# A change to a kernel

A Trainium2 kernel in Tile. Each change is traced through the code before it is run; then its result is given, and at the end why.

## The inputs

From the reference program:

~~~python
kernel_name = 'mk_hybrid_d1_jaxref_r4_5c9068'
~~~

The reference program's inputs, by name, type and shape:

~~~text
L0_attn_a_x: float32 [4, 1024, 256]
L0_attn_a_ln_gamma: float32 [256]
L0_attn_a_ln_beta: float32 [256]
L0_attn_a_w_qkv: float32 [256, 768]
L0_attn_a_b_qkv: float32 [768]
L0_attn_a_w_out: float32 [256, 256]
L0_attn_a_b_out: float32 [256]
L0_attn_b_Wk: float32 [64, 256]
L0_attn_b_Wv: float32 [64, 256]
L0_attn_b_Wq: float32 [64, 256]
L0_attn_b_Wo: float32 [256, 64]
L0_attn_b_ckw: float32 [64, 4]
L0_attn_b_ckb: float32 [64]
L0_attn_b_cvw: float32 [64, 4]
L0_attn_b_cvb: float32 [64]
L0_attn_b_cqw: float32 [64, 4]
L0_attn_b_cqb: float32 [64]
L0_attn_b_mW1: float32 [64, 64]
L0_attn_b_mW2: float32 [64, 64]
L0_attn_b_aW: float32 [64, 256]
L0_attn_b_ab: float32 [64]
L0_attn_b_eW: float32 [64, 256]
L0_attn_b_eb: float32 [64]
L0_attn_b_tW: float32 [64, 256]
L0_attn_b_tb: float32 [64]
L0_attn_b_norm_g: float32 [256]
L0_attn_b_gW: float32 [256, 256]
L0_attn_b_gb: float32 [256]
L0_ffn_weight: float32 [256, 256]
~~~

## The kernel

This version passes the check below. Parts that the changes do not touch are left out, as marked.

~~~python
from collections import deque
from contextlib import ExitStack
import concourse.bass as bass
import concourse.tile as tile
from concourse import mybir
from concourse.masks import make_identity
from concourse._compat import with_exitstack
F32 = mybir.dt.float32
AF = mybir.ActivationFunctionType
ALU = mybir.AluOpType
AX = mybir.AxisListType
PSUM = bass.MemoryType.PSUM
DRAM = bass.MemoryType.DRAM
P = 128
B, S, C = 4, 1024, 256
NT = S // P
H, HD = 16, 16
SL = 32
NG = H // 4
KR = HD + 1
VW = 8 * KR + SL - KR
D = 64
N5 = 512
EPS_LN = 1e-5
OWN = {mybir.EngineType.PE, mybir.EngineType.DVE, mybir.EngineType.Activation}
BLOCKS = ((0, 256), (256, 256), (512, 256), (768, 256))
@with_exitstack
def tile_hybrid(ctx: ExitStack, tc: tile.TileContext, x, ln_gamma, ln_beta, w_qkv, b_qkv, w_out, b_out,
# ... lines 29 to 31 left out
    V, G, A = nc.vector, nc.gpsimd, nc.scalar
    T = nc.tensor
    keep = ctx.enter_context(tc.tile_pool(name="keep", bufs=1))
    small = ctx.enter_context(tc.tile_pool(name="small", bufs=4))
    drk = ctx.enter_context(tc.tile_pool(name="drk", bufs=1, space=DRAM))
    drp = ctx.enter_context(tc.tile_pool(name="drp", bufs=2, space=DRAM))
    ident = keep.tile([P, P], F32, name="ident")
# ... lines 39 to 41 left out
    X = keep.tile([P, B, NT, C], F32, name="X")
# ... lines 43 to 47 left out
    dh = [drk.tile([P, 2, B, P], F32, name=f"dh{c}") for c in range(NT)]
    dzer = drk.tile([NG, N5], F32, name="dzer")
    def rsqrt(src, n, scale, eps, name):
        t = small.tile([P, 8], F32, tag="rs_in", name=f"rsi_{name}")
        r = small.tile([P, 8], F32, tag="rs_out", name=f"rso_{name}")
        V.tensor_scalar(t[:, :n], src, float(scale), float(eps), ALU.mult, ALU.add)
        G.tensor_tensor(out=r[:, :n], in0=t[:, :n], in1=nhalf[:, :n], op=ALU.pow)
        return r
    def norm_stats(src, n, name):
        st = small.tile([P, 4, 6], F32, tag="ln_st", name=f"st_{name}")
        mv = small.tile([P, 4, 2], F32, tag="ln_mv", name=f"mv_{name}")
        for i in range(n):
            V.bn_stats(st[:, i, :], src[i])
            V.bn_aggr(mv[:, i, :], st[:, i, :])
        r = rsqrt(mv[:, :n, 1], n, 1.0, EPS_LN, name)
# ... lines 63 to 73 stand in the diff
        return t.rearrange("p b t -> p (b t)")
    cst = ctx.enter_context(tc.tile_pool(name="cst2", bufs=1))
    wvk = cst.tile([P, 2, P], F32, name="wvk")
    wqq = cst.tile([P, 2, P], F32, name="wqq")
    wae = cst.tile([P, 2, P], F32, name="wae")
    wt = cst.tile([P, 2, D], F32, name="wt")
    woT = cst.tile([D, C], F32, name="woT")
    gwT = cst.tile([P, 2, C], F32, name="gwT")
    gb_bc = cst.tile([P, C], F32, name="gb_bc")
    cw_vk = cst.tile([P, 5], F32, name="cw_vk")
    cw_qq = cst.tile([P, 5], F32, name="cw_qq")
    b_ae = cst.tile([P, 1], F32, name="b_ae")
    b_t = cst.tile([P, 1], F32, name="b_t")
    off = cst.tile([P, 2], F32, name="off")
    ident4 = cst.tile([P, 4, P], F32, name="ident4")
    oa = cst.tile([D, P], F32, name="oa")
    oe = cst.tile([P, P], F32, name="oe")
    ot = cst.tile([P, 2], F32, name="ot")
# ... lines 92 to 97 stand in the diff
    xsp = ctx.enter_context(tc.tile_pool(name="xsp", bufs=1))
    def new_state(c):
        s1 = stp.tile([P, B, 2, D], F32, tag="s1", name=f"s1_{c}")
        s2 = stp.tile([P, B, D], F32, tag="s2", name=f"s2_{c}")
        w2 = stp.tile([D, B, D], F32, tag="w2", name=f"w2_{c}")
        return s1, s2, w2
    state = new_state(0)
    slp = ctx.enter_context(tc.tile_pool(name="slp", bufs=1))
    vp = ctx.enter_context(tc.tile_pool(name="vp", bufs=2))
    ngp = ctx.enter_context(tc.tile_pool(name="ngp", bufs=2))
    ptp = ctx.enter_context(tc.tile_pool(name="ptp", bufs=4))
    epp = ctx.enter_context(tc.tile_pool(name="epp", bufs=1))
    pools = {"a": ctx.enter_context(tc.tile_pool(name="asp", bufs=3))}
    dnp = ctx.enter_context(tc.tile_pool(name="dnp", bufs=2))
    aTp = ctx.enter_context(tc.tile_pool(name="aTp", bufs=3))
    taken = [0]
    banks = ExitStack()
    def share(**of):
        banks.close()
        for name, bufs in of.items():
            pools[name] = banks.enter_context(tc.tile_pool(name=f"ps_{name}{taken[0]}", bufs=bufs, space=PSUM))
    def mps(shape, name, columns=256):
        taken[0] += columns
        return pools["m"].tile(shape, F32, tag="m", name=name)
    kslots = [slp.tile([P, S], F32, name=f"kslot{i}") for i in range(5)]
    qslots = [slp.tile([P, N5], F32, name=f"qslot{i}") for i in range(3)]
# ... lines 124 to 126 left out
    units = [
        (k, b, tuple(range(g, g + N5 // w)))
        for k, (t0, w) in enumerate(BLOCKS)
# ... lines 130 to 135 left out
    for u, (k, b, gs) in enumerate(units):
        for e in range(len(gs)):
            k_slot[u, e] = len(k_slot) % len(kslots)
    def load_keys(u, groups):
        if u >= U:
            return
        k, b, gs = units[u]
# ... lines 143 to 149 left out
    def load_queries(u):
        if u >= U or u in qS:
            return
        k, b, gs = units[u]
        t0, w = BLOCKS[k]
# ... lines 155 to 162 left out
    def load_values(u):
        k, b, gs = units[u]
# ... lines 165 to 168 left out
    def maxima(u, n, pr):
        k, b, gs = units[u]
        j, hf = n // 2, n % 2
# ... lines 172 to 174 left out
        ps = pools["x"].tile([P, 2, N5], F32, tag="x", name=f"mx_{u}_{n}_{pr}")
# ... lines 176 to 198 left out
    def scores(u, kc, pr):
        k, b, gs = units[u]
        w = BLOCKS[k][1]
        ps = [mps([P, N5], f"sc_{u}_{kc}_{pr}") for e in range(2)]
# ... lines 203 to 209 left out
        pt = pts[u, kc, pr] = ptp.tile([P, 2, N5], F32, tag="pt", name=f"pt_{u}_{kc}_{pr}")
# ... lines 211 to 213 left out
    def weigh(u, kc, parts):
        k, b, gs = units[u]
# ... lines 216 to 228 left out
        if kc == NT - 1 and parts[-1] == 1:
            got_av[u] = pools["a"].tile([P, N5], F32, tag="a", name=f"a_{u}")
            V.tensor_copy(got_av[u], avs[u])
    got_av, outT = {}, {}
    def settle(u):
        k, b, gs = units[u]
        a, w = got_av.pop(u), BLOCKS[k][1]
        cc = gs[0] // 2
        if cc == 0:
            outT[k, b] = aTp.tile([P, 2, w], F32, tag="aT", name=f"aT_{k}_{b}")
# ... lines 239 to 243 left out
        for e in range(2):
            nc.sync.dma_start(t[e * D : (e + 1) * D, :], da[:, 1:KR, e * w : (e + 1) * w])
        yield 4
        rd = small.tile([P, 16], F32, tag="rd", name=f"rd_{u}")
        V.reciprocal(rd, dn)
        dd = drp.tile([4, N5], F32, tag="dd", name=f"dd_{u}")
        nc.sync.dma_start(dd.rearrange("i (x n) -> (i x) n", n=16), rd)
        rb = dnp.tile([P, w], F32, tag="rb", name=f"rb_{u}")
        for e in range(2):
            nc.sync.dma_start(
                rb[e * D : (e + 1) * D, :], dd[:, e * w : (e + 1) * w].unsqueeze(1).to_broadcast([4, HD, w])
            )
        yield 4
        V.tensor_mul(t, t, rb)
# ... lines 258 to 292 stand in the diff
        hnT = turned(hn, "hnT")
        yield 1
        V.tensor_add(Xi, Xi, times(hnT, ffn, "pf"))
# ... lines 296 to 315 stand in the diff
    def piece(lane):
        w = lanes[lane][0]
        n = taken[0]
        gap = next(w[0], None)
        used = taken[0] - n
        at["now"] += used / 1500
        if gap is None:
            lanes[lane].pop(0)
        else:
            w[1] = at["now"] + gap
        return used
    def beside(pace):
        at["due"] = min(at["due"] + pace, 1500)
        done = 0
        for lane in lanes:
            while lanes[lane] and lanes[lane][0][1] <= at["now"] and at["due"] >= 1 and done < 700:
                used = piece(lane)
                at["due"] -= used
                done += used
        return done
    def alone():
        while any(lanes.values()):
            due = [(w[0][1], lane) for lane, w in lanes.items() if w]
            at["now"] = max(at["now"], min(due)[0])
            piece(next(lane for t, lane in due if t <= at["now"]))
# ... lines 341 to 393 stand in the diff
                G.memset(r[:, :, 0:3], 0.0)
            else:
                G.tensor_copy(r[:, :, 0:3], carry[what])
# ... lines 397 to 432 stand in the diff
        V.memset(eta[:, :, 0:1], 0.0)
        V.memset(oma[:, :, 0:1], 0.0)
        def scan(dst, factor, added, r=slice(0, P)):
            V.tensor_tensor_scan(
                out=flat(dst)[r, :], data0=flat(factor)[r, :], data1=flat(added)[r, :], initial=0.0,
                op0=ALU.mult, op1=ALU.add,
            )
        scan(x1, eta, fe, slice(0, D))
        yield 1
        au1 = own("au1")
        scan(au1, oma, x1)
# ... lines 444 to 454 stand in the diff
        scan(ms, oma, ls)
        ps = mps(full, f"kqp_{c}", 560)
        for b in range(B):
            T.matmul(ps[:, b, :], lhsT=vk[D:, b, :], rhs=qq[D:, b, :], start=True, stop=True)
# ... lines 459 to 509 stand in the diff
        V.scalar_tensor_tensor(
            out=dra[:, 1], in0=prn, scalar=0.5, in1=nat[:, :, :D], op0=ALU.mult, op1=ALU.subtract
        )
        yield 1
        da = mps([P, B, D], f"da_{c}", 480)
# ... lines 515 to 521 stand in the diff
        n2 = small.tile([P, B], F32, tag="n2", name=f"n2_{c}")
        V.tensor_mul(n2, ss[:, 0, :], kk)
        V.tensor_mul(ss[:, 1, :], ss[:, 1, :], ss[:, 2, :])
# ... lines 525 to 581 stand in the diff
            piece("outputs")
        rp = mps([D, B, P], f"rp_{c}", 1120)
        for b in range(B):
            T.matmul(rp[:, b, :], lhsT=s2[:, b, :], rhs=hau[:, b, :], start=True, stop=False)
            T.matmul(rp[:, b, :], lhsT=rw[:, b, :], rhs=ahm[:, b, :], start=False, stop=True)
# ... lines 587 to 609 stand in the diff
                for cc in range(2):
                    T.matmul(
                        ps[:, e, :], lhsT=hidT[:, cc, p.start + e, :], rhs=gwT[:, cc, :], start=cc == 0, stop=cc == 1
                    )
# ... lines 614 to 642 stand in the diff
            for e in range(2):
# ... lines 644 to 651 stand in the diff
                ps = mps([P, P], f"{name}{cc}")
                T.transpose(ps[:, :rows], src[:rows, cc * P : (cc + 1) * P], ident[:rows, :rows])
                V.tensor_copy(dst[:, cc, :], ps[:, :rows])
        with nc.allow_non_contiguous_dma(reason="small constants"):
            for t, w_, b_, r in (
                (cw_vk, cvw, cvb, slice(0, D)), (cw_vk, ckw, ckb, slice(D, P)),
                (cw_qq, cqw, cqb, slice(0, D)), (cw_qq, cqw, cqb, slice(D, P)),
            ):
                nc.sync.dma_start(t[r, 0:4], w_)
                nc.sync.dma_start(t[r, 4:5], b_.rearrange("(p o) -> p o", o=1))
            nc.sync.dma_start(b_ae[:D, :], ab.rearrange("(p o) -> p o", o=1))
            nc.sync.dma_start(b_ae[D:, :], eb.rearrange("(p o) -> p o", o=1))
            nc.sync.dma_start(b_t[:D, :], tb.rearrange("(p o) -> p o", o=1))
            nc.sync.dma_start(b_t[D:, :], tb.rearrange("(p o) -> p o", o=1))
            ng_bc = sp.tile([P, C], F32, name="ng_bc")
# ... lines 667 to 670 left out
        for n, (dst, lo, hi) in enumerate(((wvk, Wv, Wk), (wqq, Wq, Wq), (wae, aW, eW))):
            t = sp.tile([P, C], F32, tag="nat", name=f"nat{n}")
# ... lines 673 to 676 left out
        tn = sp.tile([D, C], F32, tag="nat", name="tn")
# ... lines 678 to 684 left out
        for oc in range(2):
            o = slice(oc * P, (oc + 1) * P)
            ps = mps([P, P], f"wops{oc}")
            T.transpose(ps[:D, :], wn[:, oc, :], ident)
            V.tensor_copy(woT[:, o], ps[:D, :])
            for ic in range(2):
                ps = mps([P, P], f"gwps{oc}{ic}")
                T.transpose(ps, gn[:, oc, ic * P : (ic + 1) * P], ident)
                V.tensor_tensor(out=gwT[:, ic, o], in0=ps, in1=ng_bc[:, o], op=ALU.mult)
            yield 1
        for i in range(4):
            G.tensor_copy(ident4[:, i, :], ident)
        G.memset(oa, -0.05 / D)
        G.memset(oe, 0.45 / D)
        G.memset(ot, 0.0)
        G.memset(ot[:D, 0:1], 1.0 / D)
        G.memset(ot[D:, 1:2], 1.0 / D)
        G.memset(off[:, 0:1], 0.95)
# ... lines 703 to 709 stand in the diff
        V.tensor_copy(j2[:D, :D], ident[:D, :D])
        V.tensor_copy(j2[D:, :D], ident[D:, D:])
        yield 1
        m1 = sp.tile([D, P], F32, name="m1")
        m2 = sp.tile([D, P], F32, name="m2")
        G.memset(m1, 0.0)
        G.memset(m2, 0.0)
        nc.sync.dma_start(m1[:, D:], mW1)
        nc.sync.dma_start(m2[:, :D], mW2)
        s1, s2, w2 = state
        ps1 = mps([P, D], "m1ps")
        T.transpose(ps1, m1, ident[:D, :D])
        for b in range(B):
            for e in range(2):
                V.tensor_copy(s1[:, b, e, :], ps1)
# ... lines 725 to 731 left out
    with tc.manual_schedule(engines=OWN):
        share(m=8)
        with ExitStack() as s1_:
# ... lines 735 to 739 left out
            hTp = s1_.enter_context(tc.tile_pool(name="hTp", bufs=1))
# ... lines 741 to 761 left out
            with tc.tile_pool(name="set", bufs=1) as sp:
# ... lines 763 to 795 left out
                ones = sp.tile([P, P], F32, name="ones")
# ... lines 797 to 819 left out
            def project(b):
                hT = hTp.tile([P, 2, S], F32, tag="hT", name=f"hT_{b}")
                for hf in range(2):
# ... lines 823 to 827 left out
                    mv = small.tile([P, 4, 2], F32, tag="ln_mv", name=f"mv_a{b}{hf}")
# ... lines 829 to 859 left out
                for n in (0, 2, 1, 3):
                    dst = (dq if n < 2 else dk)[b][(n % 2) * P : (n % 2) * P + P, :]
# ... lines 862 to 874 left out
                for i in range(0, NT, 2):
                    ps = mps([P, 2, C], f"vps_{b}_{i}", 1024)
                    for e in range(2):
                        o = (i + e) * P
                        for cc in range(2):
                            T.matmul(
                                ps[:, e, :], lhsT=hT[:, cc, o : o + P], rhs=wg[:, cc, 2 * C :],
                                start=cc == 0, stop=cc == 1,
                            )
                    for e in range(2):
                        V.tensor_copy(
                            vh[:, :, i + e, :, 1:], ps[:, e, :].rearrange("p (g h d) -> p g h d", g=2, d=HD)
                        )
                    yield 1
                for g in range(2):
                    nc.sync.dma_start(dv[b][g], v[:, g])
# ... lines 891 to 904 stand in the diff
            def settling(u):
                through("settle", lambda key: key <= u - 2)
                through("finish", lambda key: key <= u - 5)
                start("settle", settle(u), u)
            todo = deque((u, n) for u in range(U) for n in range(NT))
            LIGHT, PACE = 500, 1200
            LEAD = 3
            def half(u, kc, pr):
# ... lines 913 to 925 left out
            late = None
            n0 = sum(1 for k, _, _ in units if k == 0)
            def unit(u):
                nonlocal late
                for kc in range(NT):
                    if kc == 0:
                        load_keys(u + 1, range(1, 4))
                    if kc == 3:
                        if u + 2 < n0:
                            through("before", lambda key: key <= units[u + 2][1])
# ... lines 936 to 939 left out
                    for pr in range(2):
                        half(u, kc, pr)
                        if pr == 0:
                            light = beside(PACE) < LIGHT
                        if late is not None and (light or pr == 1):
                            weigh(*late, (pr,) if light else (0, 1))
                            at["now"] += 0.2 if light else 0.4
                            if late[1] == NT - 1 and pr == 1:
# ... lines 948 to 965 stand in the diff
                for u in range(2):
                    load_queries(u)
                    load_keys(u, range(2 - u))
                load_values(0)
                for b in range(1, B):
                    start("before", project(b), b)
                    if b == 2:
                        start("before", memory_setup(sp2), b)
                for _ in range(NT + LEAD):
# ... lines 975 to 978 left out
                    unit(u)
                through("before")
        with ExitStack() as ph:
            pools["wk"] = ph.enter_context(tc.tile_pool(name="wk", bufs=3))
            pools["lp"] = ph.enter_context(tc.tile_pool(name="lp", bufs=1))
            pools["op"] = ph.enter_context(tc.tile_pool(name="op", bufs=1))
            pools["hid"] = ph.enter_context(tc.tile_pool(name="hidp", bufs=2))
            start("memory", memory())
# ... lines 987 to 994 stand in the diff
_B = ['Wk', 'Wv', 'Wq', 'Wo', 'ckw', 'ckb', 'cvw', 'cvb', 'cqw', 'cqb', 'mW1', 'mW2', 'aW', 'ab', 'eW', 'eb', 'tW', 'tb',
      'norm_g', 'gW', 'gb']
_INS = [f'L0_attn_a_{n}' for n in _A] + [f'L0_attn_b_{n}' for n in _B] + ['L0_ffn_weight']
_OUTS = [((B, S, C), 'float32')]
def kernel(**inputs):
    import numpy as _np
    import concourse.bacc as _bacc
    import concourse.tile as _tile
    from concourse import mybir as _mybir
    from concourse.bass_utils import run_bass_kernel_spmd as _run
    nc = _bacc.Bacc("TRN2", target_bir_lowering=False, num_devices=1)
    arrays, args = {}, []
    for name in _INS:
        a = _np.ascontiguousarray(inputs[name])
        arrays[f"in_{name}_dram"] = a
        args.append(nc.dram_tensor(f"in_{name}_dram", a.shape, _mybir.dt.from_np(a.dtype), kind="ExternalInput").ap())
    for i, (shape, dtype) in enumerate(_OUTS):
        dt = _mybir.dt.from_np(_np.dtype(dtype))
        args.append(nc.dram_tensor(f"out_{i}_dram", shape, dt, kind="ExternalOutput").ap())
# ... lines 1014 to 1016 left out
    got = tuple(r.results[0][f"out_{i}_dram"] for i in range(len(_OUTS)))
    return got[0]
~~~

## The check

Each version is built for the chip and then run in the instruction-level simulator with its race detector on. The run must end, and the outputs must be finite and agree with the reference within bounds. A version can fail by a data race, a semaphore race, a deadlock, NaN or inf, wrong values, a read of memory that it has not written, or a refusal by the build. The simulator fills memory that was never written with NaN and refuses most reads of bytes that still belong to an earlier tile. Tile gives a tile its slot at its first write; tiles of one tag take their slots in the order in which the code first writes them, while other ready work may be reordered; a deadlock over slots is found when the kernel is built.

## Change 1, to the kernel above

~~~diff
--- before.py
+++ after.py
@@ -63,11 +63,15 @@
         nb = small.tile([P, 4], F32, tag="ln_nb", name=f"nb_{name}")
         G.tensor_mul(nb[:, :n], mv[:, :n, 0], r[:, :n])
         G.tensor_scalar(nb[:, :n], nb[:, :n], -1.0, None, ALU.mult)
-        return r, nb
+        return mv, r, nb
     def norm_apply(dst, src, rn, n):
-        r, nb = rn
+        mv, r, nb = rn
         for i in range(n):
             A.activation(dst[i], src[i], AF.Identity, scale=r[:, i : i + 1], bias=nb[:, i : i + 1])
+    def norm_apply_here(dst, src, rn, n):
+        mv, r, nb = rn
+        for i in range(n):
+            V.tensor_scalar(dst[i], src[i], mv[:, i, 0:1], r[:, i : i + 1], ALU.subtract, ALU.mult)
     def row(src):
         return src.rearrange("(o c) -> o c", o=1).partition_broadcast(P)
     def flat(t):
@@ -92,6 +96,7 @@
     j1 = cst.tile([P, P], F32, name="j1")
     j2 = cst.tile([P, P], F32, name="j2")
     thn = cst.tile([P, NT, B], F32, name="thn")
+    els = [cst.tile([P, B], F32, name=f"el{i}") for i in range(2)]
     fe = cst.tile([P, B, P], F32, name="fe")
     x1 = cst.tile([P, B, P], F32, name="x1")
     stp = ctx.enter_context(tc.tile_pool(name="stp", bufs=2))
@@ -258,35 +263,63 @@
         yield 1
         if cc == 1:
             ended(u)
+    def settle_here(u):
+        k, b, gs = units[u]
+        a, w = got_av.pop(u), BLOCKS[k][1]
+        at = pools["wk"].tile([P, 2, H // 2, HD], F32, tag="w", name="at_last")
+        tp = mps([P, 2, H // 2, SL], "tp_last")
+        for e in range(2):
+            for g in range(2):
+                T.transpose(
+                    tp[:, e, 4 * g : 4 * g + 4, :].rearrange("p h s -> p (h s)"),
+                    a[:, g * w + e * P : g * w + (e + 1) * P], ident,
+                )
+        rd = small.tile([P, 2, H // 2], F32, tag="rd", name="rd_last")
+        V.reciprocal(rd, tp[:, :, :, 0])
+        for e in range(2):
+            V.tensor_tensor(
+                out=at[:, e], in0=tp[:, e, :, 1:KR], in1=rd[:, e].unsqueeze(2).to_broadcast([P, H // 2, HD]), op=ALU.mult
+            )
+        ps = mps([P, 2, P], "aTp_last")
+        for e in range(2):
+            T.transpose(ps[:, e, :], at[:, e].rearrange("p h d -> p (h d)"), ident)
+            A.copy(outT[k, b][:, 1, e * P : (e + 1) * P], ps[:, e, :])
     xs_of = {}
-    def finish(b, t):
+    def finish(b, t, m=2, buf=None):
         k = max(i for i, (t0, w) in enumerate(BLOCKS) if t0 <= t * P)
         o = t * P - BLOCKS[k][0]
         n = f"{b}_{t}"
-        ts = range(2)
+        ts = range(m)
+        if buf is None:
+            def buf(tag, name):
+                return epp.tile([P, 2, C], F32, tag=tag, name=f"{name}_{n}")
         def turned(src, name):
-            ps = mps([P, 2, 2, P], f"{name}p_{n}", 256)
+            ps = mps([P, 2, m, P], f"{name}p_{n}", 256)
             for e in ts:
                 for cc in range(2):
                     T.transpose(ps[:, cc, e, :], src[:, e, cc * P : (cc + 1) * P], ident)
-            dst = epp.tile([P, 2, 2, P], F32, tag="tT", name=f"{name}_{n}")
+            if name == "hdT" and t in hids:
+                for e in ts:
+                    A.copy(hids[t + e][:, :, b, :], ps[:, :, e, :])
+                return hids[t][:, :, b : b + 1, :]
+            dst = buf("tT", name)[:, :m, :].rearrange("p e (c t) -> p c e t", c=2)
             A.copy(dst, ps)
             return dst
         def times(srcT, w, name):
-            ps = mps([P, 2, C], f"{name}_{n}", 1024)
+            ps = mps([P, m, C], f"{name}_{n}", 1024)
             for e in ts:
                 for cc in range(2):
                     T.matmul(ps[:, e, :], lhsT=srcT[:, cc, e, :], rhs=w[:, cc, :], start=cc == 0, stop=cc == 1)
             return ps
         def normed(name):
             src = [X[:, b, t + e, :] for e in ts]
-            hn = epp.tile([P, 2, C], F32, tag="hn", name=f"{name}_{n}")
-            rn = norm_stats(src, 2, f"{name}{n}")
+            hn = buf("hn", name)
+            rn = norm_stats(src, m, f"{name}{n}")
             yield 1
-            norm_apply([hn[:, e, :] for e in ts], src, rn, 2)
+            (norm_apply if m > 1 else norm_apply_here)([hn[:, e, :] for e in ts], src, rn, m)
             return hn
-        Xi = X[:, b, t : t + 2, :]
-        aT = outT[k, b][:, :, o : o + 2 * P].rearrange("p c (e t) -> p c e t", e=2)
+        Xi = X[:, b, t : t + m, :]
+        aT = outT[k, b][:, :, o : o + m * P].rearrange("p c (e t) -> p c e t", e=m)
         V.tensor_add(Xi, Xi, times(aT, wo, "po"))
         hn = yield from normed("hn")
         yield 2
@@ -296,20 +329,24 @@
         hd = yield from normed("hd")
         yield 2
         hdT = turned(hd, "hdT")
-        for e in ts:
-            nc.sync.dma_start(dh[t + e][:, :, b, :], hdT[:, :, e, :])
+        if t not in hids:
+            for e in ts:
+                nc.sync.dma_start(dh[t + e][:, :, b, :], hdT[:, :, e, :])
         yield 1
         through("before", lambda key: key <= 2)
         if k not in xs_of:
             xs_of[k] = xsp.tile([P, BLOCKS[k][1] // P, 2, P], F32, tag="xs", name=f"xs_{k}")
         hf = slice(D * (b // 2), D * (b // 2) + D)
-        tps = mps([P, 2, P], f"tps_{n}", 512)
+        tps = mps([P, m, P], f"tps_{n}", 512)
         for cc in range(2):
             T.matmul(tps[hf], lhsT=wt[:, cc, :], rhs=hdT[:, cc], start=cc == 0, stop=cc == 1)
-        A.activation(xs_of[k][hf, o // P : o // P + 2, b % 2, :], tps[hf], AF.Identity, bias=b_t[hf])
+        A.activation(xs_of[k][hf, o // P : o // P + m, b % 2, :], tps[hf], AF.Identity, bias=b_t[hf])
         yield 1
     carry = {}
-    lanes = {"settle": [], "finish": [], "memory": [], "outputs": [], "before": []}
+    got = [{} for c in range(NT)]
+    lanes = {name: [] for name in (
+        "settle", "finish", "memory", "ready", "answers", "theta", "last", "outputs", "before"
+    )}
     at = {"now": 0.0, "due": 0}
     def start(lane, gen, key=None):
         lanes[lane].append([gen, at["now"], key])
@@ -341,53 +378,59 @@
     def through(lane, first=lambda key: True):
         while lanes[lane] and first(lanes[lane][0][2]):
             piece(lane)
-    def theta(k):
-        xs = xs_of.pop(k)
-        n = BLOCKS[k][1] // P
-        for h in range(0, n, 2):
-            xh = xs[:, h : h + 2].rearrange("p c b t -> p (c b t)")
-            u = pools["wk"].tile([P, N5], F32, tag="w", name=f"u_{k}_{h}")
-            V.scalar_tensor_tensor(out=u, in0=xh, scalar=-1.0, in1=xh, op0=ALU.mult, op1=ALU.min)
-            A.activation(u, u, AF.Exp)
-            w = pools["wk"].tile([P, N5], F32, tag="w", name=f"w_{k}_{h}")
-            V.tensor_scalar(w, u, 1.0, None, ALU.add)
-            yield 1
-            V.scalar_tensor_tensor(out=u, in0=w, scalar=-1.0, in1=u, op0=ALU.add, op1=ALU.subtract)
-            A.activation(w, w, AF.Ln)
-            G.tensor_sub(w, w, u)
-            V.scalar_tensor_tensor(out=w, in0=xh, scalar=0.0, in1=w, op0=ALU.max, op1=ALU.add)
-            yield 2
-            ps = mps([P, 2, 2, 2], f"thp_{k}_{h}", 256)
-            for c in range(2):
-                for b in range(2):
-                    o = (2 * c + b) * P
-                    T.matmul(ps[:, c, :, b], lhsT=w[:, o : o + P], rhs=ot, start=True, stop=True)
-            c0 = BLOCKS[k][0] // P + h
-            V.tensor_scalar(
-                thn[:, c0 : c0 + 2, :], ps.rearrange("p c h b -> p c (h b)"), -0.01, None, ALU.mult
-            )
-            yield 1
+    def theta(k, cs):
+        xh = xs_of[k][:, cs].rearrange("p c b t -> p (c b t)")
+        m = cs.stop - cs.start
+        u, w = (
+            pools["lp"].tile([P, N5], F32, tag=f"th{name}", name=f"{name}_{k}_{cs.start}")[:, : 2 * m * P]
+            for name in "uw"
+        )
+        V.scalar_tensor_tensor(out=u, in0=xh, scalar=-1.0, in1=xh, op0=ALU.mult, op1=ALU.min)
+        yield 1
+        A.activation(u, u, AF.Exp)
+        yield 1
+        V.tensor_scalar(w, u, 1.0, None, ALU.add)
+        V.scalar_tensor_tensor(out=u, in0=w, scalar=-1.0, in1=u, op0=ALU.add, op1=ALU.subtract)
+        yield 1
+        A.activation(w, w, AF.Ln)
+        G.tensor_sub(w, w, u)
+        yield 1
+        V.scalar_tensor_tensor(out=w, in0=xh, scalar=0.0, in1=w, op0=ALU.max, op1=ALU.add)
+        yield 2
+        ps = mps([P, m, 2, 2], f"thp_{k}_{cs.start}", 256)
+        for c in range(m):
+            for b in range(2):
+                o = (2 * c + b) * P
+                T.matmul(ps[:, c, :, b], lhsT=w[:, o : o + P], rhs=ot, start=True, stop=True)
+        c0 = BLOCKS[k][0] // P + cs.start
+        V.tensor_scalar(thn[:, c0 : c0 + m, :], ps.rearrange("p c h b -> p c (h b)"), -0.01, None, ALU.mult)
+        yield 1
     def load_hid(c):
         while c - 2 in hids:
             piece("outputs")
         t = hids[c] = pools["hid"].tile([P, 2, B, P], F32, tag="hid", name=f"hid_{c}")
         nc.sync.dma_start(t, dh[c])
+        got[c]["hid"] = True
     hids = {}
-    def chunk(c, box):
-        wk, lp = pools["wk"], pools["lp"]
-        full = [P, B, P]
-        def work(name):
-            return wk.tile(full, F32, tag="w", name=f"{name}_{c}")
-        def own(name, shape=full, tag=None):
-            return lp.tile(shape, F32, tag=tag or name, name=f"{name}_{c}")
+    full = [P, B, P]
+    def work(name, c):
+        return pools["wk"].tile(full, F32, tag="w", name=f"{name}_{c}")
+    def shared(name, c, shape=full, tag=None):
+        return pools["lp"].tile(shape, F32, tag=tag or name, name=f"{name}_{c}")
+    def outer(dst, rows, factors):
+        G.tensor_tensor(
+            out=dst.rearrange("p b (e d) -> p b e d", e=2), in0=rows.unsqueeze(2).to_broadcast([P, B, 2, D]),
+            in1=factors.unsqueeze(3).to_broadcast([P, B, 2, D]), op=ALU.mult,
+        )
+    def prepare(c, g, own):
+        wk = pools["wk"]
         hidT = hids[c]
         def projected(w, name):
             ps = mps(full, f"{name}_{c}", 1024)
             for cc in range(2):
                 T.matmul(ps, lhsT=w[:, cc, :], rhs=hidT[:, cc], start=cc == 0, stop=cc == 1)
             return ps
-        got = {}
-        for what, w, cw in (("vk", wvk, cw_vk), ("qq", wqq, cw_qq)):
+        def convolved(what, w, cw):
             ps = projected(w, f"{what}ps")
             r = wk.tile([P, B, P + 3], F32, tag="w", name=f"r{what}_{c}")
             if c == 0:
@@ -397,36 +440,42 @@
             A.copy(r[:, :, 3:], ps)
             carry[what] = small.tile([P, B, 3], F32, tag=f"cy{what}", name=f"cy{what}_{c}", bufs=2)
             G.tensor_copy(carry[what], r[:, :, P : P + 3])
-            y = got[what] = own(what)
+            y = own(what)
             A.activation(y, r[:, :, 0:P], AF.Identity, scale=cw[:, 0:1], bias=cw[:, 4:5])
             for j in range(1, 4):
                 V.scalar_tensor_tensor(
                     out=y, in0=r[:, :, j : j + P], scalar=cw[:, j : j + 1], in1=y, op0=ALU.mult, op1=ALU.add
                 )
-            yield 0
-        vk, qq = got["vk"], got["qq"]
-        ps = projected(wae, "aeps")
-        sg = work("sg")
-        A.activation(sg, ps, AF.Tanh, bias=b_ae, scale=0.5)
+            g[what] = y
+            return y
+        vk = convolved("vk", wvk, cw_vk)
         yield 1
         ps = mps(full, f"natp_{c}", 256)
         for b in range(B):
             T.transpose(ps[:, b, :], vk[:, b, :], ident)
         nat = own("nat")
         A.copy(nat, ps)
-        sq = wk.tile([P, B, D], F32, tag="w", name=f"sqk_{c}")
+        sq = own("ms")[:, :, :D]
         G.tensor_mul(sq, nat[:, :, D:], nat[:, :, D:])
+        g["nat"] = nat
+        yield 0
+        qq = convolved("qq", wqq, cw_qq)
         kk = small.tile([P, B], F32, tag="kk", name=f"kk_{c}")
         V.tensor_reduce(kk, sq, AX.X, ALU.add)
+        g["kk"] = kk
         yield 0
+        ps = projected(wae, "aeps")
+        sg = own("kqm")
+        A.activation(sg, ps, AF.Tanh, bias=b_ae, scale=0.5)
+        yield 1
         pa = mps(full, f"pa_{c}", 512)
         T.matmul(flat(pa), lhsT=oa, rhs=flat(sg)[:D, :], start=True, stop=True)
-        oma = own("oma", tag="m1")
+        oma = own("m1")
         A.activation(oma, pa, AF.Identity, bias=off[:, 0:1])
         yield 0
         pe = mps(full, f"pe_{c}", 256)
         T.matmul(flat(pe), lhsT=oe[D:, :], rhs=flat(sg)[D:, :], start=True, stop=True)
-        eta = own("eta", tag="m2")
+        eta = own("m2")
         A.activation(eta, pe, AF.Identity, bias=off[:, 1:2])
         V.tensor_copy(fe[:, :, 0:1], eta[:, :, 0:1])
         V.tensor_copy(x1[D:, :, 0:1], oma[D:, :, 0:1])
@@ -444,11 +493,11 @@
         au2 = own("au2")
         nc.sync.dma_start(au2[:D], au1[D:])
         nc.sync.dma_start(au2[D:], au1[:D])
-        el = small.tile([P, B], F32, tag="el", name=f"el_{c}")
+        el = els[c % 2]
         with nc.allow_non_contiguous_dma(reason="a column"):
             nc.sync.dma_start(el[D:, :], x1[:D, :, P - 1])
         yield 1
-        ls = work("ls")
+        ls = own("dzw")
         scan(ls, eta, ident4)
         yield 1
         ms = own("ms")
@@ -459,51 +508,52 @@
         kqm = own("kqm")
         V.tensor_mul(kqm, ps, ms)
         G.tensor_mul(qq, qq, au1)
+        if c + 1 < NT:
+            lm, ml = (small.tile([P, B, 2], F32, tag=name, name=f"{name}_{c}") for name in ("lm", "ml"))
+            for n, t in ((0, ls), (1, ms)):
+                G.tensor_copy(lm[:, :, n], t[:, :, P - 1])
+                G.tensor_copy(ml[:, :, 1 - n], t[:, :, P - 1])
+            xl = small.tile([P, B], F32, tag="xl", name=f"xl_{c}")
+            G.tensor_copy(xl, x1[:, :, P - 1])
+            kl = shared("kl", c)
+            outer(kl, nat[:, :, D:], lm)
+            g.update(ml=ml, kl=kl, xl=xl, el=el, au1=au1)
+        g.update(au2=au2, ms=ms, kqm=kqm)
+        yield 0
+    def until(g, *names):
+        while any(name not in g for name in names):
+            yield 0.5
+    def advance(c, g, box, own):
         last = c + 1 == NT
-        if not last:
-            lT = small.tile([P, B], F32, tag="lT", name=f"lT_{c}")
-            G.tensor_copy(lT, ls[:, :, P - 1])
-            mT = small.tile([P, B], F32, tag="mT", name=f"mT_{c}")
-            G.tensor_copy(mT, ms[:, :, P - 1])
-            kl = own("kl")
-            for t, o in ((lT, 0), (mT, D)):
-                G.tensor_mul(kl[:, :, o : o + D], nat[:, :, D:], t.unsqueeze(2).to_broadcast([P, B, D]))
-            ds = []
-            for name, j, au, xe in (("d1", j1, au1, x1[:, :, P - 1 : P]), ("d2", j2, au2, el.unsqueeze(2))):
-                d = own(name)
-                t = work(f"{name}t")
-                h = slice(0, D) if name == "d1" else slice(D, P)
-                G.tensor_mul(d, j.unsqueeze(1).to_broadcast(full), au[:, :, P - 1 : P].to_broadcast(full))
-                G.tensor_mul(t[h], ident.unsqueeze(1).to_broadcast(full)[h], xe[h].to_broadcast([D, B, P]))
-                G.tensor_add(d[h], d[h], t[h])
-                ds.append(d)
-            d1, d2 = ds
-        yield 0
-        s1, s2, w2 = box["state"]
+        yield from until(g, "vk")
+        vk = g["vk"]
+        s1, s2, w2 = g["state"] = box["state"]
         zT = mps([D, B, P], f"zT_{c}", 560)
         for b in range(B):
             T.matmul(zT[:, b, :], lhsT=s1[D:, b, 0, :], rhs=vk[D:, b, :], start=True, stop=True)
-        aT = own("aT", [D, B, P])
+        aT = g["aT"] = own("aT")[:D]
         A.activation(aT, zT, AF.Tanh, scale=0.5)
         V.scalar_tensor_tensor(out=aT, in0=aT, scalar=1.0, in1=zT, op0=ALU.add, op1=ALU.mult)
         yield 0
         zn = mps([P, B, D], f"zn_{c}", 480)
         for b in range(B):
             T.matmul(zn[:, b, :], lhsT=vk[D:, b, :], rhs=s1[D:, b, 0, :], start=True, stop=True)
-        dra = own("dra", [P, 3, B, D])
-        sn = own("sn", [P, B, D])
+        dra = shared("dra", c, [P, 3, B, D])
+        sn = shared("sn", c, [P, B, D])
         A.activation(sn, zn, AF.Tanh, scale=0.5)
         V.scalar_tensor_tensor(out=dra[:, 2], in0=sn, scalar=1.0, in1=zn, op0=ALU.add, op1=ALU.mult)
-        t1 = own("t1", [P, B, D])
+        t1 = shared("t1", c, [P, B, D])
         V.scalar_tensor_tensor(out=t1, in0=sn, scalar=-1.0, in1=dra[:, 2], op0=ALU.add, op1=ALU.mult)
         V.scalar_tensor_tensor(out=t1, in0=t1, scalar=-0.5, in1=sn, op0=ALU.mult, op1=ALU.add)
         yield 1
         prT = mps([D, B, P], f"prT_{c}", 560)
         for b in range(B):
             T.matmul(prT[:, b, :], lhsT=s2[:D, b, :], rhs=aT[:, b, :], start=True, stop=True)
-        rT = own("rT", [D, B, P], tag="sq")
+        rT = shared("rT", c, [D, B, P], tag="sq")
         V.scalar_tensor_tensor(out=rT, in0=prT, scalar=0.5, in1=vk[:D], op0=ALU.mult, op1=ALU.subtract)
         yield 0
+        yield from until(g, "nat")
+        nat = g["nat"]
         prn = mps([P, B, D], f"prn_{c}", 480)
         for b in range(B):
             T.matmul(prn[:, b, :], lhsT=aT[:, b, :], rhs=s2[:D, b, :], start=True, stop=True)
@@ -515,7 +565,9 @@
         for b in range(B):
             T.matmul(da[:, b, :], lhsT=rT[:, b, :], rhs=w2[:, b, :], start=True, stop=True)
         V.scalar_tensor_tensor(out=dra[:, 0], in0=t1, scalar=1.0, in1=da, op0=ALU.add, op1=ALU.mult)
-        sq = own("sq", [P, 3, B, D])
+        yield from until(g, "kk")
+        kk = g["kk"]
+        sq = shared("sq", c, [P, 3, B, D])
         A.activation(sq, dra, AF.Square)
         ss = small.tile([P, 3, B], F32, tag="ss", name=f"ss_{c}")
         V.tensor_reduce(ss, sq, AX.X, ALU.add)
@@ -525,57 +577,76 @@
         V.tensor_add(n2, n2, ss[:, 1, :])
         V.tensor_scalar(n2, n2, 0.01, 1e-12, ALU.mult, ALU.max)
         G.tensor_tensor(out=n2, in0=n2, in1=nhalf[:, :B], op=ALU.pow)
-        yield 1
+        if not last:
+            yield from until(g, "kl")
+            kept = []
+            for name, src, f in (
+                ("s1a", s1[:, :, 0, :], g["au1"][:, :, P - 1 : P]), ("s1e", s1[:, :, 0, :], g["xl"].unsqueeze(2)),
+                ("s2a", s2, g["au2"][:, :, P - 1 : P]), ("s2e", s2, g["el"].unsqueeze(2)),
+            ):
+                t = shared(name, c, [P, B, D])
+                G.tensor_mul(t, src, f.to_broadcast([P, B, D]))
+                kept.append(t)
+        yield 1
+        yield from until(g, "theta")
         wt_ = small.tile([P, B], F32, tag="wt", name=f"wt_{c}")
         V.scalar_tensor_tensor(out=wt_, in0=n2, scalar=1.0, in1=thn[:, c, :], op0=ALU.min, op1=ALU.mult)
-        dzw = own("dzw", [P, B, 2, D])
+        dzw = g["dzw"] = own("dzw").rearrange("p b (e d) -> p b e d", e=2)
         wb = wt_.unsqueeze(2).to_broadcast([P, B, D])
         V.tensor_mul(dzw[:, :, 0, :], dra[:, 0], wb)
         G.tensor_copy(dzw[:, :, 1, :], dzw[:, :, 0, :])
-        rw = own("rw", [P, B, D])
+        rw = g["rw"] = shared("rw", c, [P, B, D], tag=f"rw{c % 2}")
         V.tensor_mul(rw, dra[:, 1], wb)
         if not last:
-            al = work("al")
-            for t, o in ((mT, 0), (lT, D)):
-                G.tensor_mul(al[:, :, o : o + D], dra[:, 2], t.unsqueeze(2).to_broadcast([P, B, D]))
-        yield 2
+            al = work("al", c)
+            outer(al, dra[:, 2], g["ml"])
+        yield 1
         if not last:
             after = new_state(c + 1)
-            p2 = mps([P, B, D], f"p2_{c}", 960)
-            for b in range(B):
-                T.matmul(p2[:, b, :], lhsT=d2[:, b, :], rhs=s2[:, b, :], start=True, stop=False)
-                T.matmul(p2[:, b, :], lhsT=al[:, b, :], rhs=rw[:, b, :], start=False, stop=True)
-            A.copy(after[1], p2)
-            yield 0
-            p1 = mps([P, B, D], f"p1_{c}", 960)
-            for b in range(B):
-                T.matmul(p1[:, b, :], lhsT=d1[:, b, :], rhs=s1[:, b, 0, :], start=True, stop=False)
-                T.matmul(p1[:, b, :], lhsT=kl[:, b, :], rhs=dzw[:, b, 0, :], start=False, stop=True)
+            def states(name, ones, kept, left, right):
+                ps = mps([P, B, D], f"{name}_{c}", 1000)
+                o = ps.rearrange("p b d -> p (b d)")
+                T.matmul(o, lhsT=ones, rhs=kept[0].rearrange("p b d -> p (b d)"), start=True, stop=False)
+                for b in range(B):
+                    T.matmul(
+                        ps[:, b, :], lhsT=left[:, b, :], rhs=right[:, b, :], start=False, stop=False, skip_group_check=True
+                    )
+                T.matmul(o, lhsT=ident, rhs=kept[1].rearrange("p b d -> p (b d)"), start=False, stop=True)
+                return ps
+            p1 = states("p1", j1, kept[:2], g["kl"], dzw[:, :, 0, :])
             V.tensor_copy(after[0][:, :, 0, :], p1)
             A.copy(after[0][:, :, 1, :], p1)
             yield 0
+            p2 = states("p2", j2, kept[2:], al, rw)
+            A.copy(after[1], p2)
+            yield 0
+            pw = mps([D, B, D], f"pw_{c}", 160)
+            for b in range(B):
+                T.transpose(pw[:, b, :], after[1][:D, b, :], ident[:D, :D])
+            A.copy(after[2], pw)
+            box["state"] = after
+            yield 0
+        g["through"] = True
+    def retrieve(c, g, box, own):
+        yield from until(g, "through", "kqm")
+        s1, s2, w2 = g["state"]
+        qq, kqm, ms, au2, aT, dzw, rw = (g[name] for name in ("qq", "kqm", "ms", "au2", "aT", "dzw", "rw"))
         hp_ = mps(full, f"hp_{c}", 1120)
         for b in range(B):
             T.matmul(hp_[:, b, :], lhsT=s1[:, b].rearrange("p e o -> p (e o)"), rhs=qq[:, b, :], start=True, stop=False)
             T.matmul(
                 hp_[:, b, :], lhsT=dzw[:, b].rearrange("p e o -> p (e o)"), rhs=kqm[:, b, :], start=False, stop=True
             )
-        h = own("h", tag="m1")
+        h = own("m1")
         A.activation(h, hp_, AF.Tanh, scale=0.5)
         V.scalar_tensor_tensor(out=h, in0=h, scalar=1.0, in1=hp_, op0=ALU.add, op1=ALU.mult)
-        hau = own("hau", tag="m2")
+        hau = own("m2")
         G.tensor_mul(hau, h, au2)
-        if not last:
-            pw = mps([D, B, D], f"pw_{c}", 160)
-            for b in range(B):
-                T.transpose(pw[:, b, :], after[1][:D, b, :], ident[:D, :D])
-            A.copy(after[2], pw)
-            box["state"] = after
         yield 1
         ah = mps(full, f"ah_{c}", 560)
         for b in range(B):
             T.matmul(ah[:, b, :], lhsT=aT[:, b, :], rhs=h[:D, b, :], start=True, stop=True)
-        ahm = work("ahm")
+        ahm = work("ahm", c)
         V.tensor_mul(ahm, ah, ms)
         yield 1
         while ("ret", c - 1) in box:
@@ -587,23 +658,13 @@
         ret = box["ret", c] = pools["op"].tile([D, B, P], F32, tag="ret", name=f"ret_{c}")
         A.activation(ret, rp, AF.Copy, scale=0.5)
         yield 0
-    def output(c, box):
-        op = pools["op"]
-        ret, hidT = box["ret", c], hids[c]
-        o2 = op.tile([P, B, C], F32, tag="o2", name=f"o2_{c}")
-        gt = op.tile([P, B, C], F32, tag="gt", name=f"gt_{c}")
+    def output(c, box, groups, op, add):
+        yield from until(got[c], "hid")
+        hidT = hids[c]
+        o2 = op("o2", c)
+        gt = op("gt", c)
         ss = small.tile([P, B], F32, tag="oss", name=f"oss_{c}")
         pairs = [slice(0, 2), slice(2, 4)]
-        for p in pairs:
-            ps = mps([P, 2, C], f"ops_{c}_{p.start}", 512)
-            for e in range(2):
-                T.matmul(ps[:, e, :], lhsT=ret[:, p.start + e, :], rhs=woT, start=True, stop=True)
-            A.copy(o2[:, p, :], ps)
-            for b in (p.start, p.start + 1):
-                A.activation(gt[:, b, :], o2[:, b, :], AF.Square, accum_out=ss[:, b : b + 1])
-            if p is pairs[1]:
-                box.pop(("ret", c))
-            yield 0
         for p in pairs:
             ps = mps([P, 2, C], f"gps_{c}_{p.start}", 1024)
             for e in range(2):
@@ -614,29 +675,51 @@
             V.tensor_tensor(
                 out=gt[:, p, :], in0=ps, in1=gb_bc.unsqueeze(1).to_broadcast([P, 2, C]), op=ALU.add
             )
-            if p is pairs[1]:
+            if p is pairs[1] and c + 2 < NT:
                 hids.pop(c)
             yield 0
-        r = rsqrt(ss, B, 1.0 / C, 1e-6, f"o{c}")
-        yield 1
-        for b in range(B):
-            V.scalar_tensor_tensor(
-                out=gt[:, b, :], in0=o2[:, b, :], scalar=r[:, b : b + 1], in1=gt[:, b, :], op0=ALU.mult, op1=ALU.mult
+        while ("ret", c) not in box:
+            yield 1
+        ret = box["ret", c]
+        for p in pairs:
+            ps = mps([P, 2, C], f"ops_{c}_{p.start}", 512)
+            for e in range(2):
+                T.matmul(ps[:, e, :], lhsT=ret[:, p.start + e, :], rhs=woT, start=True, stop=True)
+            A.copy(o2[:, p, :], ps)
+            for b in (p.start, p.start + 1):
+                junk = pools["op"].tile([P, C], F32, tag="junk", name=f"junk_{c}_{b}")
+                A.activation(junk, o2[:, b, :], AF.Square, accum_out=ss[:, b : b + 1])
+            if p is pairs[1]:
+                box.pop(("ret", c))
+            yield 0
+        r, rn = {}, {}
+        for q in groups:
+            r[q.start] = rsqrt(ss[:, q], q.stop - q.start, 1.0 / C, 1e-6, f"o{c}_{q.start}")
+        yield 1
+        for q in groups:
+            for b in range(q.start, q.stop):
+                o = b - q.start
+                V.scalar_tensor_tensor(
+                    out=gt[:, b, :], in0=o2[:, b, :], scalar=r[q.start][:, o : o + 1], in1=gt[:, b, :],
+                    op0=ALU.mult, op1=ALU.mult,
+                )
+            add(X[:, q, c, :], X[:, q, c, :], gt[:, q, :])
+            if add is not V.tensor_add:
+                yield 2
+            rn[q.start] = norm_stats([X[:, b, c, :] for b in range(q.start, q.stop)], q.stop - q.start, f"e{c}_{q.start}")
+            yield 1
+        for q in groups:
+            (norm_apply_here if q.start else norm_apply)(
+                [o2[:, b, :] for b in range(q.start, q.stop)], [X[:, b, c, :] for b in range(q.start, q.stop)],
+                rn[q.start], q.stop - q.start,
             )
-        Xc = X[:, :, c, :]
-        G.tensor_add(Xc, Xc, gt)
-        yield 2
-        xb = [X[:, b, c, :] for b in range(B)]
-        rn = norm_stats(xb, B, f"e{c}")
-        yield 1
-        norm_apply([o2[:, b, :] for b in range(B)], xb, rn, B)
-        yield 2
+            yield 2 if q is groups[-1] and add is not V.tensor_add else 0
         for p in pairs:
             ps = mps([P, 2, 2, P], f"oth_{c}_{p.start}", 256)
             for e in range(2):
                 for cc in range(2):
                     T.transpose(ps[:, cc, e, :], o2[:, p.start + e, cc * P : (cc + 1) * P], ident)
-            hT = op.tile([P, 2, 2, P], F32, tag="hT", name=f"ohT_{c}_{p.start}")
+            hT = pools["op"].tile([P, 2, 2, P], F32, tag="hT", name=f"ohT_{c}_{p.start}")
             A.copy(hT, ps)
             yield 1
             pf = mps([P, 2, C], f"opf_{c}_{p.start}", 1024)
@@ -644,8 +727,10 @@
                 for cc in range(2):
                     T.matmul(pf[:, e, :], lhsT=hT[:, cc, e, :], rhs=ffn[:, cc, :], start=cc == 0, stop=cc == 1)
             V.tensor_add(gt[:, p, :], X[:, p, c, :], pf)
+            if len(groups) > 1 or p is pairs[1]:
+                q = p if len(groups) > 1 else slice(0, B)
+                nc.sync.dma_start(out[q, c * P : (c + 1) * P, :].rearrange("b p c -> p b c"), gt[:, q, :])
             yield 1
-        nc.sync.dma_start(out[:, c * P : (c + 1) * P, :].rearrange("b p c -> p b c"), gt)
     def memory_setup(sp):
         def transposed(dst, src, rows, name):
             for cc in range(2):
@@ -703,7 +788,7 @@
         G.memset(off[:, 1:2], 0.5)
         G.memset(fe, 0.0)
         G.memset(x1, 0.0)
-        for t in (j1, j2):
+        for t in (j1, j2, *els):
             G.memset(t, 0.0)
         V.tensor_copy(j1[:D, D:], ident[:D, :D])
         V.tensor_copy(j1[D:, D:], ident[D:, D:])
@@ -891,14 +976,17 @@
             for _ in project(0):
                 pass
             left = [B * (w // P) for t0, w in BLOCKS]
+            def thetas(k, cs):
+                yield from theta(k, cs)
+                for c in range(NT)[BLOCKS[k][0] // P :][cs]:
+                    got[c]["theta"] = True
             def ended(u):
                 k, b, gs = units[u]
                 def tile_of(t):
                     yield from finish(b, t)
                     left[k] -= 2
                     if left[k] == 0:
-                        yield from theta(k)
-                        left[k] = None
+                        start("theta", thetas(k, slice(0, BLOCKS[k][1] // P)))
                 t0, w = BLOCKS[k]
                 for t in range(t0 // P, (t0 + w) // P, 2):
                     start("finish", tile_of(t), u)
@@ -948,18 +1036,68 @@
                                 settling(late[0])
                     late = (u, kc)
             box = {"state": state}
+            def to_put(c):
+                return lambda name, c: pools["op"].tile([P, B, C], F32, tag=name, name=f"{name}_{c}")
             def memory():
-                for k, (t0, w) in enumerate(BLOCKS):
-                    while left[k] is not None:
+                for k, (t0, w) in enumerate(BLOCKS[:-1]):
+                    while left[k]:
                         yield 1
                     c0, c1 = t0 // P, (t0 + w) // P
                     load_hid(c0)
                     for c in range(c0, c1):
-                        yield from chunk(c, box)
-                        start("outputs", output(c, box))
+                        def own(name):
+                            return shared(name, c)
+                        yield from prepare(c, got[c], own)
+                        yield from advance(c, got[c], box, own)
+                        yield from retrieve(c, got[c], box, own)
+                        start("outputs", output(c, box, [slice(0, B)], to_put(c), G.tensor_add))
                         if c + 1 < c1:
                             load_hid(c + 1)
                             yield 1
+            def rest():
+                k, (t0, w) = len(BLOCKS) - 1, BLOCKS[-1]
+                cs = range(t0 // P, (t0 + w) // P)
+                for c in cs:
+                    hids[c] = ptp.tile([P, 2, B, P], F32, tag="pt", name=f"hid_{c}")
+                    nc.sync.dma_start(hids[c][:, :, : B - 1, :], dh[c][:, :, : B - 1, :])
+                spare = [t[:, i * N5 : (i + 1) * N5] for t in kslots for i in range(2)] + qslots
+                def owner(c):
+                    held = {}
+                    def own(name):
+                        if c == cs[0]:
+                            return shared(name, c)
+                        if name not in held:
+                            held[name] = spare.pop().rearrange("p (b t) -> p b t", b=B)
+                        return held[name]
+                    return own
+                own = {c: owner(c) for c in cs}
+                def tile_of(c):
+                    held = spare.pop(0).rearrange("p (e c) -> p e c", c=C)
+                    buf = None if c == cs[0] else lambda tag, name: held[:, tag == "tT" :, :]
+                    yield from finish(B - 1, c, 1, buf)
+                    got[c]["hid"] = True
+                    start("theta", thetas(k, slice(c - cs[0], c - cs[0] + 1)))
+                def ready():
+                    for c in cs:
+                        yield from until(got[c], "hid")
+                        yield from prepare(c, got[c], own[c])
+                def chain():
+                    for c in cs:
+                        yield from advance(c, got[c], box, own[c])
+                def answers():
+                    for c in cs:
+                        yield from retrieve(c, got[c], box, own[c])
+                for c in cs:
+                    start("finish", tile_of(c))
+                start("memory", chain())
+                start("answers", answers())
+                start("ready", ready())
+                for c in cs:
+                    if c + 1 < NT:
+                        start("outputs", output(c, box, [slice(0, B)], to_put(c), G.tensor_add))
+                    else:
+                        of = lambda name, c: ptp.tile([P, B, C], F32, tag="pt", name=f"{name}_{c}")
+                        start("last", output(c, box, [slice(0, 2), slice(2, 4)], of, V.tensor_add))
             share(x=2, av=1, m=3)
             with ExitStack() as ph:
                 sp2 = ph.enter_context(tc.tile_pool(name="set2", bufs=1))
@@ -987,8 +1125,10 @@
             for u in range(n0, U):
                 unit(u)
             weigh(*late, (0, 1))
-            settling(late[0])
+            through("settle")
             share(m=8)
+            settle_here(late[0])
+            rest()
             alone()
             banks.close()
 _A = ['x', 'ln_gamma', 'ln_beta', 'w_qkv', 'b_qkv', 'w_out', 'b_out']
~~~

### Trace

1. Hunks in order.
- `norm_stats` also returns `mv`; new `norm_apply_here` on VectorE.
- `els`: two [P,B] constants, zeroed in setup.
- `settle_here`: last unit normalised through PE transposes (PSUM tag `m`); `finish` gains `m`, `buf` and a direct write into `hids`.
- The `dh` store is skipped when `t in hids`; new lanes.
- `theta` gets its own lane, `lp` tags `thu`, `thw`.
- `chunk` splits into `prepare`, `advance`, `retrieve`; `ms`, `kqm`, `dzw`, `m1`, `m2` are each used twice; `d1`/`d2` give way to `states`.
- `output`: gate first, `junk`, groups, store per pair.
- `rest()`: chunks 6 and 7 on concurrent lanes, `ptp` tiles, `kslots`/`qslots` as spares.

2. `settle_here` layout. `settle` moves `da[:, 1:KR, e*w:(e+1)*w]` to partitions `e*D..`, so channel = group·64 + head·16 + d. Here `tp[:, e, 4g:4g+4, :]` takes columns `g*256 + e*128`, and `at[:, e]` flattens to g·64+h·16+d: the same order. `tp` is 2·8·32 = 512 fp32, one bank. Each VectorE op has one PSUM input. `outT[3,3]` comes from `settle(30)`, which `through("settle")` completes first. `left[3]` never reaches 0, and `memory` stops at `BLOCKS[:-1]`.

3. Does `states` equal the old product? Old `d1` = `j1`·au plus `ident`·x1 on partitions 0–63 only; new adds `ident`ᵀ(`s1`·`xl`) over all 128. `x1[D:]` is zeroed by `G.memset(x1, 0.0)` and only column 0 is rewritten, so `xl[D:]` = 0. For p2, `el[:D]` stays 0 through `for t in (j1, j2, *els)`, and the DMA fills `el[D:]`. `lm` = (ls, ms) and `ml` = (ms, ls) match the old `kl` and `al` orders. The sums agree.

4. PSUM flags in `states`. The Trainium skill, PSUM — Partial Sum Buffer, states that a first matmul clears the bank's written-bits and sets them where it writes, and that later ones add where set. The `start=True` matmul covers 128 partitions × 256 columns; the four per-b matmuls and the last one have `start=False` and all add. One group per bank.

5. Is `dh[6]`, `dh[7]` for b = 0..2 written before `rest()` reads it? With 32 units, b outer, `finish(2, 6)` has key 29, and `settling(30)` forces only keys ≤ 25. `settle(29)` starts at kc 0 of unit 30 with gaps 4+4+1; `finish` then needs about 9 gaps. Units 30 and 31 give 32 `beside` calls, and these two lanes are served first. The clock steps in `half` are left out, so completion is likely but unproven. A pending `finish` would mean an unwritten read and a [P,1,P] `rhs` against a two-tile `tps`.

6. `t in hids` for earlier blocks: `load_hid(c0)` follows `while left[k]`, so every `finish` of that block has ended.

7. Spare count. `spare` holds 5·2+3 = 13. `tile_of` pops 2. Chunk 7 asks for vk, nat, ms, qq, kqm, m1, m2, au1, au2, dzw, aT = 11. Exactly enough. `held[:, True:, :]` is half 1 for `tT`; `hn` uses half 0: disjoint.

8. `ptp` has 4 slots: `hid_6`, `hid_7`, `gt_7`, `o2_7`. All `pt` tiles are read by the final `weigh` before. Column b = 3 of each `hid` is written by `A.copy` in `turned` before `got[c]["hid"]` is set.

9. Can `dzw` overwrite `ls`? Both are `own("dzw")`. Chunk 6 passes `until(g, "kl")`, set at the end of `prepare`. Chunk 7 is `last` and skips that; from there only `until(g, "theta")` precedes the write. `thetas(3, 1:2)` and `prepare(7)` both start when `hid` 7 is set. `prepare` reaches `scan(ms, oma, ls)` after five gaps of 1; `theta` needs gaps 1,1,1,1,2,1 over six pieces. In `alone`, `ready` precedes `theta` in lane order, so `theta` gets about one piece per `ready` gap. By hand: vk ends 0.68, ae 3.9, pe 5.4, au1 6.4, `ls` 7.4, `ms` 8.4, the flag near 10.6. The scan comes first; lane order closes it.

10. Other reuses. `sq` (tag ms) is reduced into `kk` before `ms` is written; `sg` (kqm) is read by `pa`, `pe` before `kqm`. `h`, `hau` follow `until(g, "through", "kqm")`. `rw{c%2}`, `els[c%2]` and the copy `xl` keep chunk 6's values from chunk 7's writes.

11. `prepare(6)` uses single-slot `lp` tags and `carry` from chunk 5. It starts only after `finish(3, 6)`, about 11 clock units into `alone`, where `memory` ranks above `ready`; chunks 4 and 5 also had roughly six units beforehand. Overlap is improbable.

12. `xs` has one slot; `theta(k)` must be traced before block k+1's first `finish` ends, two units later. `advance` polls with zero columns while it lacks the flag, which leaves `theta` the budget.

13. Tag `hT` has one slot, held over a `yield 1`, shared by outputs 6 and 7. `ret` 6 appears some units after `hid` 7 and output 6 needs about 8 more gaps; `ret` 7 needs the flag at 10.6, three retrieve pieces, then about 4 gaps. Output 6 likely ends before output 7 reaches `hT`. `wk` holds at most `al`, `r`, `ahm`: 3 of 3.

14. Operands. `norm_apply_here` takes two fp32 pointer scalars of one dtype. `outer` and the `kept` products read only SBUF on GpSimd. `output` stores pair (0,2) and (2,4) for chunk 7, all four rows otherwise.

15. Space. `lp` gains 4 KiB (`thu`, `thw`), 4 KiB (`kept`), 1 KiB (`rw`), loses 4 KiB (`d1`, `d2`); `op` gains 1 KiB. Net about 6 KiB per partition. Shapes in `vp`, `ngp` and `keep` are left out, so the total cannot be formed; the printed tiles already make it tight.

16. Weighing. No fault is certain on the printed lines. Possible ones, in order met: SBUF space at build, a pending `finish(2, 6)` at `rest()`, a slot cycle among the closing lanes. The riskiest new access is the `dzw` write of chunk 7 over `ls`, closed by `yield from until(g, "theta")` with `ready` ahead of `theta`. The version is expected to pass.

Verdict before the run: it passes the check (chance of passing: 66 in 100).

### Result

The version deadlocked.

~~~text
DeadlockException: Deadlock detected!
Tile v_13_5622 (needed by I-5623, InstDMACopy from kernel.py::172) is waiting for a slot of tag 'v' of pool 'vp' (bufs=2); all of that tag's slots are held by v_11_4802, v_12_5240.
Tile xs_1_5388 (needed by I-5392, InstActivation from kernel.py::343) is waiting for a slot of tag 'xs' of pool 'xsp' (bufs=1); all of that tag's slots are held by xs_0_2379.
Tile sc_11_6_0_5420 (needed by I-5422, InstMatmult from kernel.py::211) is waiting for a slot of tag 'm' of pool 'ps_m14592' (bufs=3); all of that tag's slots are held by sc_11_5_1_5399, sc_11_5_1_5400, tps_0_2_5389.
If the tiles on a line above must be live at the same time, raise bufs= for their tag or give some of them another tag.
  line 1154, in kernel: with _tile.TileContext(nc) as tc:
~~~

## Trying a fix

Activation I-5392, the `A.activation` into `xs_1` inside `finish(0, 2)`, waits for the one `xs` slot, held by `xs_0`. The last read of `xs_0` is the VectorE maximum in `theta(0)`, which needs the `Ln` on Activation. No other printed line reads `xs_0`, so that read must be traced after I-5392; Activation keeps program order, hence the cycle. Before the change `theta(k)` ran inside `tile_of`, ahead of the next block. Now it has its own lane behind `memory`, whose 1024-column pieces make `done < 700` end `beside`. Step 12 trusted that pace. The waits of `sc_11_6_0` and `v_13` are likely its consequences. The repair must finish pending thetas before a new `xs` tile; `rest()` also needs earlier `finish` and `memory` work traced before its loads and `prepare(6)`.

~~~diff
--- before.py
+++ after.py
@@ -336,4 +336,5 @@
         through("before", lambda key: key <= 2)
         if k not in xs_of:
+            through("theta")
             xs_of[k] = xsp.tile([P, BLOCKS[k][1] // P, 2, P], F32, tag="xs", name=f"xs_{k}")
         hf = slice(D * (b // 2), D * (b // 2) + D)
@@ -1056,4 +1057,7 @@
                             yield 1
             def rest():
+                through("finish")
+                through("theta")
+                through("memory")
                 k, (t0, w) = len(BLOCKS) - 1, BLOCKS[-1]
                 cs = range(t0 // P, (t0 + w) // P)
~~~

All four finishes of a block precede the next block's first in one lane, so `theta(k)` is already queued when `through("theta")` runs, and its reads come before the new `xs` write. Draining finish, theta, then memory in `rest()` leaves no poll without its producer and adds no tile. Remaining risks are slots among the closing lanes, which the first deadlock hid, and the lanes' changed clock. SBUF space is unlikely to fail, since allocation reached this deadlock. Chance of passing: 77 in 100.

The patched version passed the check.

The run confirms that the two hunks together pass; it was simulated, not run on a chip. `through("theta")` before `xsp.tile(...)` cures the fault. The three drains in `rest()` add more order than this deadlock needs: `prepare(6)` can no longer be traced among unfinished chunk-5 pieces of `memory`, and pending `theta` pieces lose their gaps. The need for the second hunk is not proven. The messages do not show how far `theta(0)` had been traced, so that the column limit in `beside` held it back is inferred.

## Why change 1 failed

By Tile's rule the slot of `xs` is freed only after every read of the tile that holds it. Before the change, `yield from theta(k)` ran inside `tile_of`, and `piece` serves only `lanes[lane][0]`, so no later `finish` began before `theta` ended. The Trainium skill, PSUM — Partial Sum Buffer, states that the ScalarE and VectorE queues are strict FIFO; that `manual_schedule(engines=OWN)` keeps the traced order is likely.

On a chip. The build stops while the instructions are being ordered, so no program exists and nothing reaches a chip.

The trace in hindsight. Step 12 named the condition and did not test it: "`theta(k)` must be traced before block k+1's first `finish` ends, two units later. `advance` polls with zero columns while it lacks the flag, which leaves `theta` the budget." No line enforces that order; the step closed on timing. The two units separate the keys 7 and 9, not the end of one `finish` from the next: `settling` forces `finish` only for keys ≤ u − 5.

The budget claim skipped what precedes the poll. `memory` now waits only on `while left[k]`, so `prepare` (4656 columns) and `advance` (2560) can run up to the poll in a lane above `theta`, which needs five pieces to reach its last read. Step 16 dropped this risk and looked at the closing lanes.

The code behind the space and `dzw` suspicions is unchanged in the patched version and did not fail in the check. The pending `finish(2, 6)` of step 5 and the overlap of step 11 are now excluded by the drains in `rest()`; the failing run did not show either. Step 5 also miscounted on the printed lines: `unit` calls `beside(PACE)` only under `if pr == 0`, once per `kc`, so units 30 and 31 give 16 such calls, not 32 (the body of `half` is left out).

To carry over. When the reader of a one-slot tile is moved from an in-line `yield from` to its own lower-ranked lane under a fixed engine order, find the line that forces all its reads to be traced before the next tile of that tag is first written. An estimate of slack does not close it.
